# Perceiver block: context low-part residuals shared between the Vector and Pool engines, with query splitting, pair look-ahead matmuls and the last expert additions rescheduled

A Trainium2 kernel in raw Bass, reviewed for correctness before it was run.

## The reference

~~~python
import numpy as np
import jax
import jax.numpy as jnp
def _softmax(x, axis=-1):
    return jax.nn.softmax(x, axis=axis)
def _gelu(x):
    return jax.nn.gelu(x, approximate=True)
def _silu(x):
    return jax.nn.silu(x)
def _sigmoid(x):
    return jax.nn.sigmoid(x)
def _layernorm(x, axis=-1, eps=1e-05):
    m = jnp.mean(x, axis=axis, keepdims=True)
    v = jnp.var(x, axis=axis, keepdims=True)
    return (x - m) / jnp.sqrt(v + eps)
def _scatter_add(tgt, idx, src, axis=0):
    return tgt.at[idx].add(src)
def _segment_sum(src, seg, n):
    return jax.ops.segment_sum(src, seg, n)
kernel_name = 'mk_perceiver_d1_seqx_r4_420608'
def setup_inputs(seed: int=0):
    np.random.seed(seed)
    _w = jnp.asarray
    def _rec_inputs():
        import jax
        import jax.numpy as jnp
        _rk = jax.random.key(seed)
        x = -0.0002928 + 1 * jax.random.normal(jax.random.fold_in(_rk, 1), (1, 256, 256), jnp.float32)
        _lenS = 256 - jax.random.randint(jax.random.fold_in(_rk, 7), (1,), 0, max(1, 256 // 4) + 1, jnp.int32)
        _lenS2 = 4096 - jax.random.randint(jax.random.fold_in(_rk, 8), (1,), 0, max(1, 4096 // 4) + 1, jnp.int32)
        _ctx_768P = jax.random.normal(jax.random.fold_in(_rk, 11), (1, 16, 192), jnp.float32)
        _ctx_768c = jax.random.dirichlet(jax.random.fold_in(_rk, 511), 0.3 * jnp.ones((16,), jnp.float32), (1, 4096))
        _ctx_768t = jnp.einsum('bsk,bkd->bsd', _ctx_768c, _ctx_768P)
        _ctx_768t = _ctx_768t * jax.lax.rsqrt(jnp.mean(jnp.square(_ctx_768t)) + 1e-12) * 0.953939
        ctx_768 = -0.00423632 + 0.9977 * (_ctx_768t + 0.3 * jax.random.normal(jax.random.fold_in(_rk, 611), (1, 4096, 192), jnp.float32))
        return (x, ctx_768)
    x, ctx_768 = _rec_inputs()
    def _L0_xattn_setup():
        import jax, jax.numpy as jnp
        import numpy as np
        B, N, QD = (2, 512, 256)
        CTX_LEN, TCD = (77, 192)
        NUM_PROMPT, PD = (64, 256)
        HEADS, DIM_HEAD = (8, 64)
        INNER = HEADS * DIM_HEAD
        SCALE = DIM_HEAD ** (-0.5)
        key = jax.random.key(seed)
        ks = jax.random.split(key, 10)
        s = lambda *sh: 1.0 / np.sqrt(sh[0])
        return {'x': jax.random.normal(ks[0], (B, N, QD), jnp.float32), 'context': jax.random.normal(ks[1], (B, CTX_LEN, TCD), jnp.float32), 'prompt': jax.random.normal(ks[2], (1, NUM_PROMPT, PD), jnp.float32), 'w_prompt': jax.random.normal(ks[3], (PD, TCD), jnp.float32) * s(PD), 'w_img': jax.random.normal(ks[4], (QD, TCD), jnp.float32) * s(QD), 'w_q': jax.random.normal(ks[5], (QD, INNER), jnp.float32) * s(QD), 'w_k': jax.random.normal(ks[6], (TCD, INNER), jnp.float32) * s(TCD), 'w_v': jax.random.normal(ks[7], (TCD, INNER), jnp.float32) * s(TCD), 'w_out': jax.random.normal(ks[8], (INNER, QD), jnp.float32) * s(INNER), 'b_out': jax.random.normal(ks[9], (QD,), jnp.float32) * 0.01}
    _L0_xattn_all = _L0_xattn_setup()
    _L0_xattn_in = {k: v for k, v in _L0_xattn_all.items() if k in ('prompt', 'w_prompt', 'w_img', 'w_q', 'w_k', 'w_v', 'w_out', 'b_out')}
    del _L0_xattn_all
    def _L0_attn_setup():
        import jax, jax.numpy as jnp
        import numpy as np
        import math
        B, T, C = (2, 512, 256)
        H, L = (16, 64)
        DH = C // H
        DHE = DH // 2
        THETA = 10000.0
        def _rope_cache(t, dim):
            inv_freq = 1.0 / THETA ** (jnp.arange(0, dim, 2, dtype=jnp.float32) / dim)
            freqs = jnp.arange(t, dtype=jnp.float32)[:, None] * inv_freq[None, :]
            emb = jnp.concatenate((freqs, freqs), axis=-1)
            return (jnp.cos(emb), jnp.sin(emb))
        def _apply_rope(x, cos, sin):
            x1 = x[..., 0::2]
            x2 = x[..., 1::2]
            rot = jnp.stack((-x2, x1), axis=-1).reshape(x.shape)
            return x * cos[None, None] + rot * sin[None, None]
        key = jax.random.key(seed)
        ks = jax.random.split(key, 10)
        s = 0.02
        return {'x': jax.random.normal(ks[0], (B, T, C), jnp.float32), 'Wq_down': jax.random.normal(ks[1], (C, H * L), jnp.float32) * s, 'Wk_down': jax.random.normal(ks[2], (C, H * L), jnp.float32) * s, 'Wv_down': jax.random.normal(ks[3], (C, H * L), jnp.float32) * s, 'Wq_up_c': jax.random.normal(ks[4], (L, DHE), jnp.float32) * s, 'Wq_up_e': jax.random.normal(ks[5], (L, DHE), jnp.float32) * s, 'Wk_up_c': jax.random.normal(ks[6], (L, DHE), jnp.float32) * s, 'Wk_up_e': jax.random.normal(ks[7], (L, DHE), jnp.float32) * s, 'Wv_up': jax.random.normal(ks[8], (L, DH), jnp.float32) * s, 'Wc': jax.random.normal(ks[9], (C, C), jnp.float32) * s}
    _L0_attn_all = _L0_attn_setup()
    _L0_attn_in = {k: v for k, v in _L0_attn_all.items() if k in ('Wq_down', 'Wk_down', 'Wv_down', 'Wq_up_c', 'Wq_up_e', 'Wk_up_c', 'Wk_up_e', 'Wv_up', 'Wc')}
    del _L0_attn_all
    def _L0_ffn_setup():
        import jax, jax.numpy as jnp
        import numpy as np
        TOP_K = 2
        def _swiglu_mlp(x, wgu, wd, inter):
            gu = x @ wgu
            a = jax.nn.silu(gu[:, :inter]) * gu[:, inter:]
            return a @ wd
        key = jax.random.key(seed)
        ks = jax.random.split(key, 6)
        H, I, E = (256, 704, 8)
        B, S = (2, 256)
        w = 0.02
        return {'x': jax.random.normal(ks[0], (B, S, H), jnp.float32), 'gate_w': jax.random.normal(ks[1], (H, E), jnp.float32) * w, 'base_wgu': jax.random.normal(ks[2], (H, 2 * I), jnp.float32) * w, 'base_wd': jax.random.normal(ks[3], (I, H), jnp.float32) * w, 'exp_wgu': jax.random.normal(ks[4], (E, H, 2 * I), jnp.float32) * w, 'exp_wd': jax.random.normal(ks[5], (E, I, H), jnp.float32) * w}
    _L0_ffn_all = _L0_ffn_setup()
    _L0_ffn_in = {k: v for k, v in _L0_ffn_all.items() if k in ('gate_w', 'base_wgu', 'base_wd', 'exp_wgu', 'exp_wd')}
    del _L0_ffn_all
    return {'x': x, 'ctx_768': ctx_768, 'L0_xattn_prompt': _L0_xattn_in['prompt'], 'L0_xattn_w_prompt': _L0_xattn_in['w_prompt'], 'L0_xattn_w_img': _L0_xattn_in['w_img'], 'L0_xattn_w_q': _L0_xattn_in['w_q'], 'L0_xattn_w_k': _L0_xattn_in['w_k'], 'L0_xattn_w_v': _L0_xattn_in['w_v'], 'L0_xattn_w_out': _L0_xattn_in['w_out'], 'L0_xattn_b_out': _L0_xattn_in['b_out'], 'L0_attn_Wq_down': _L0_attn_in['Wq_down'], 'L0_attn_Wk_down': _L0_attn_in['Wk_down'], 'L0_attn_Wv_down': _L0_attn_in['Wv_down'], 'L0_attn_Wq_up_c': _L0_attn_in['Wq_up_c'], 'L0_attn_Wq_up_e': _L0_attn_in['Wq_up_e'], 'L0_attn_Wk_up_c': _L0_attn_in['Wk_up_c'], 'L0_attn_Wk_up_e': _L0_attn_in['Wk_up_e'], 'L0_attn_Wv_up': _L0_attn_in['Wv_up'], 'L0_attn_Wc': _L0_attn_in['Wc'], 'L0_ffn_gate_w': _L0_ffn_in['gate_w'], 'L0_ffn_base_wgu': _L0_ffn_in['base_wgu'], 'L0_ffn_base_wd': _L0_ffn_in['base_wd'], 'L0_ffn_exp_wgu': _L0_ffn_in['exp_wgu'], 'L0_ffn_exp_wd': _L0_ffn_in['exp_wd']}
def reference(x, ctx_768, L0_xattn_prompt, L0_xattn_w_prompt, L0_xattn_w_img, L0_xattn_w_q, L0_xattn_w_k, L0_xattn_w_v, L0_xattn_w_out, L0_xattn_b_out, L0_attn_Wq_down, L0_attn_Wk_down, L0_attn_Wv_down, L0_attn_Wq_up_c, L0_attn_Wq_up_e, L0_attn_Wk_up_c, L0_attn_Wk_up_e, L0_attn_Wv_up, L0_attn_Wc, L0_ffn_gate_w, L0_ffn_base_wgu, L0_ffn_base_wd, L0_ffn_exp_wgu, L0_ffn_exp_wd):
    import jax
    import jax.numpy as jnp
    def _L0_xattn_ref(x, context, prompt, w_prompt, w_img, w_q, w_k, w_v, w_out, b_out):
        import jax, jax.numpy as jnp
        import numpy as np
        B, N, QD = (2, 512, 256)
        CTX_LEN, TCD = (77, 192)
        NUM_PROMPT, PD = (64, 256)
        HEADS, DIM_HEAD = (8, 64)
        INNER = HEADS * DIM_HEAD
        SCALE = DIM_HEAD ** (-0.5)
        b, n, _ = x.shape
        q = x @ w_q
        prompt_ctx = jnp.broadcast_to(prompt @ w_prompt, (b, NUM_PROMPT, TCD))
        img_ctx = x @ w_img
        ctx = jnp.concatenate([context, prompt_ctx, img_ctx], axis=1)
        k = ctx @ w_k
        v = ctx @ w_v
        split = lambda t: t.reshape(b, t.shape[1], HEADS, DIM_HEAD).transpose(0, 2, 1, 3)
        qh, kh, vh = (split(q), split(k), split(v))
        sim = jnp.einsum('bhid,bhjd->bhij', qh, kh) * SCALE
        attn = jax.nn.softmax(sim, axis=-1)
        out = jnp.einsum('bhij,bhjd->bhid', attn, vh)
        out = out.transpose(0, 2, 1, 3).reshape(b, n, INNER)
        return out @ w_out + b_out
    def _L0_attn_ref(x, Wq_down, Wk_down, Wv_down, Wq_up_c, Wq_up_e, Wk_up_c, Wk_up_e, Wv_up, Wc):
        import jax, jax.numpy as jnp
        import numpy as np
        import math
        B, T, C = (2, 512, 256)
        H, L = (16, 64)
        DH = C // H
        DHE = DH // 2
        THETA = 10000.0
        def _rope_cache(t, dim):
            inv_freq = 1.0 / THETA ** (jnp.arange(0, dim, 2, dtype=jnp.float32) / dim)
            freqs = jnp.arange(t, dtype=jnp.float32)[:, None] * inv_freq[None, :]
            emb = jnp.concatenate((freqs, freqs), axis=-1)
            return (jnp.cos(emb), jnp.sin(emb))
        def _apply_rope(x, cos, sin):
            x1 = x[..., 0::2]
            x2 = x[..., 1::2]
            rot = jnp.stack((-x2, x1), axis=-1).reshape(x.shape)
            return x * cos[None, None] + rot * sin[None, None]
        b, t, c = x.shape
        q_lat = (x @ Wq_down).reshape(b, t, H, L)
        k_lat = (x @ Wk_down).reshape(b, t, H, L)
        v_lat = (x @ Wv_down).reshape(b, t, H, L)
        q_c = jnp.einsum('bthl,ld->bhtd', q_lat, Wq_up_c)
        q_e = jnp.einsum('bthl,ld->bhtd', q_lat, Wq_up_e)
        k_c = jnp.einsum('bthl,ld->bhtd', k_lat, Wk_up_c)
        k_e = jnp.einsum('bthl,ld->bhtd', k_lat, Wk_up_e)
        v = jnp.einsum('bthl,ld->bhtd', v_lat, Wv_up)
        cos, sin = _rope_cache(t, DHE)
        q = jnp.concatenate([q_c, _apply_rope(q_e, cos, sin)], axis=-1)
        k = jnp.concatenate([k_c, _apply_rope(k_e, cos, sin)], axis=-1)
        scale = 1.0 / math.sqrt(DH)
        scores = jnp.einsum('bhqd,bhkd->bhqk', q, k) * scale
        causal = jnp.tril(jnp.ones((t, t), dtype=bool))
        scores = jnp.where(causal[None, None], scores, -jnp.inf)
        att = jax.nn.softmax(scores, axis=-1)
        y = jnp.einsum('bhqk,bhkd->bhqd', att, v)
        y = y.transpose(0, 2, 1, 3).reshape(b, t, c)
        return y @ Wc
    def _L0_ffn_ref(x, gate_w, base_wgu, base_wd, exp_wgu, exp_wd):
        import jax, jax.numpy as jnp
        import numpy as np
        TOP_K = 2
        def _swiglu_mlp(x, wgu, wd, inter):
            gu = x @ wgu
            a = jax.nn.silu(gu[:, :inter]) * gu[:, inter:]
            return a @ wd
        orig_shape = x.shape
        H = orig_shape[-1]
        I = base_wd.shape[0]
        E = gate_w.shape[1]
        xt = x.reshape(-1, H)
        T = xt.shape[0]
        base_y = _swiglu_mlp(xt, base_wgu, base_wd, I)
        logits = xt @ gate_w
        probs = jax.nn.softmax(logits.astype(jnp.float32), axis=-1)
        topw, topi = jax.lax.top_k(probs, TOP_K)
        topw = topw / jnp.sum(topw, axis=-1, keepdims=True)
        topw = topw.astype(x.dtype)
        cw = jnp.zeros((T, E), x.dtype).at[jnp.arange(T)[:, None], topi].add(topw)
        out = base_y
        for e in range(E):
            ye = _swiglu_mlp(xt, exp_wgu[e], exp_wd[e], I)
            out = out + cw[:, e:e + 1] * ye
        return out.reshape(orig_shape)
    x = x + _L0_xattn_ref(_layernorm(x, axis=-1), ctx_768, L0_xattn_prompt, L0_xattn_w_prompt, L0_xattn_w_img, L0_xattn_w_q, L0_xattn_w_k, L0_xattn_w_v, L0_xattn_w_out, L0_xattn_b_out)
    x = x + _L0_attn_ref(_layernorm(x, axis=-1), L0_attn_Wq_down, L0_attn_Wk_down, L0_attn_Wv_down, L0_attn_Wq_up_c, L0_attn_Wq_up_e, L0_attn_Wk_up_c, L0_attn_Wk_up_e, L0_attn_Wv_up, L0_attn_Wc)
    x = x + _L0_ffn_ref(_layernorm(x, axis=-1), L0_ffn_gate_w, L0_ffn_base_wgu, L0_ffn_base_wd, L0_ffn_exp_wgu, L0_ffn_exp_wd)
    return x
_drawn_inputs = setup_inputs
def setup_inputs(seed=0):
    import zlib
    import numpy as np
    out = dict(_drawn_inputs(seed))
    spreads = {}
    factors = {'L0_xattn_prompt': 8.0,
     'L0_xattn_w_prompt': 8.0,
     'L0_xattn_w_img': 5.908,
     'L0_xattn_b_out': 149.676,
     'L0_attn_Wq_down': 8.0,
     'L0_attn_Wk_down': 8.0,
     'L0_attn_Wv_down': 8.0,
     'L0_attn_Wq_up_c': 8.0,
     'L0_attn_Wq_up_e': 8.0,
     'L0_attn_Wk_up_c': 8.0,
     'L0_attn_Wk_up_e': 8.0,
     'L0_attn_Wv_up': 8.0,
     'L0_attn_Wc': 8.0,
     'L0_ffn_gate_w': 19.116,
     'L0_ffn_exp_wgu': 15.059,
     'L0_ffn_exp_wd': 15.14,
     'L0_ffn_base_wgu': 8.0,
     'L0_ffn_base_wd': 8.0}
    for name, (base, spread) in spreads.items():
        noise = np.random.default_rng([zlib.crc32(name.encode()), seed]).standard_normal(out[name].shape)
        drawn = base * np.exp(spread * noise) if base else spread * noise
        out[name] = jnp.asarray(drawn.astype(out[name].dtype))
    for name, factor in factors.items():
        out[name] = (out[name] * factor).astype(out[name].dtype)
    return out
~~~

## The kernel before

This version passed the check below.

Parts that the change does not touch are left out, as marked.

~~~python
import math
from contextlib import ExitStack
import numpy as np
import concourse.bass as bass
from concourse import mybir
F32 = mybir.dt.float32
F32R = mybir.dt.float32r
ALU = mybir.AluOpType
ACT = mybir.ActivationFunctionType
AX_X = mybir.AxisListType.X
P = 128
T, C = 256, 256
TT, CC = T // P, C // P
D_CTX = 192
REST = D_CTX - P
N_CTX, N_PROMPT = 4096, 64
KEYS = N_CTX + N_PROMPT + T
JT = (KEYS + P - 1) // P
CHUNK = 512
NCH = (KEYS + CHUNK - 1) // CHUNK
XH, XD = 8, 64
PAIRS = XH // 2
AH, AL, AD = 16, 64, 16
AG = AH // 4
WPAD = C + 16
E, I = 8, 704
IFULL, ITAIL = I // P, I % P
ICH = IFULL + 1
EPS = 1e-5
NEG = -1e30
# ... lines 31 to 38 left out
RAW = ((0, 1), (1, 2), (2, 4), (4, 6), (6, 8))
KEYS_AT = {0: NCH - 1} | {4 * c + 3: c for c in range(NCH - 1)}
LOOKS_AT = {}
# ... lines 42 to 45 left out
LAG = 3
VG = [(_jt, min(_jt + 2, JT)) for _jt in range(0, JT, 2)]
# ... lines 48 to 50 left out
def rope_tables():
# ... lines 52 to 57 left out
    for r in range(4):
# ... lines 59 to 61 left out
        tab[swapped, :T] = sin.T * np.tile(np.float32([-1, 1]), half // 2)[:, None]
# ... lines 63 to 66 left out
def perceiver(nc, x, ctxT, promptT, w_prompt, w_img, w_q, w_k, w_v, w_out, b_out, wdT, ups, w_c,
              gate_w, base_wgu, base_wd, exp_wgu, exp_wd, rope, out):
    with ExitStack() as stack:
        sem_of = {}
        def sem(name):
            sem_of[name] = stack.enter_context(nc.semaphore(name))
# ... lines 73 to 80 left out
        def psum(name):
            return stack.enter_context(nc.psum_tensor(name, [P, 512], F32))
# ... lines 83 to 106 left out
        RING = 8
# ... lines 108 to 154 left out
        SLOT = (CC * 2 * I + ICH * C) * 4
# ... lines 156 to 176 left out
        NSLOT = 4
# ... lines 178 to 214 left out
        ST, PJ, PR, PV, DEN = bank[0:3], bank[3], bank[4:6], bank[6], bank[7]
        XT = PR
        x_in, wdt_in, up_in, qw_in, cw_in, kw_in, vw_in, misc_in = (sem(n) for n in (
            "x_in", "wdt_in", "up_in", "qw_in", "cw_in", "kw_in", "vw_in", "misc_in"))
        raw_in = [sem(f"raw_in{i}") for i in range(len(RAW))]
        ffn_in = [sem(f"ffn_in{i}") for i in range(NSLOT)]
        wc_in, wc_zero = sem("wc_in"), sem("wc_zero")
        wout_in = sem("wout_in")
        out_done, tab_in, gsel_ready = sem("out_done"), sem("tab_in"), sem("gsel_ready")
        const_ready, bd_zero, bd_ready = sem("const_ready"), sem("bd_zero"), sem("bd_ready")
        fold_done, fold_out = sem("fold_done"), sem("fold_out")
        ln_ready, sd_ready, xn_ready, xt_done, xt_ready = (
            sem("ln_ready"), sem("sd_ready"), sem("xn_ready"), sem("xt_done"), sem("xt_ready"))
        dchain = sem("dchain")
        qp_done, qh_ready, ql_ready = sem("qp_done"), sem("qh_ready"), sem("ql_ready")
        xc_done = sem("xc_done")
        whi, wlo = sem("whi"), sem("wlo")
        chi, c1lo, c1lo8, crlo = sem("chi"), sem("c1lo"), sem("c1lo8"), sem("crlo")
        vp_done, vp_out = sem("vp_done"), sem("vp_out")
        kp_done, khi, klo = sem("kp_done"), sem("khi"), sem("klo")
        pr_done, pr_max = sem("pr_done"), sem("pr_max")
        dg_ready, mb_done, mb_ready = sem("dg_ready"), sem("mb_done"), sem("mb_ready")
        st_done, mid_ready, e_ready, pv_done = sem("st_done"), sem("mid_ready"), sem("e_ready"), sem("pv_done")
        rden_ready = sem("rden_ready")
        dsp_ready = sem("dsp_ready")
        quad_done = sem("quad_done")
        den_out, pv_out, db_done, ot_ready = sem("den_out"), sem("pv_out"), sem("db_done"), sem("ot_ready")
        xo_done, xb_ready = sem("xo_done"), sem("xb_ready")
        kb_done, k2_ready = sem("kb_done"), sem("k2_ready")
        qk_done, qk_ready, v2_done, v2_ready = sem("qk_done"), sem("qk_ready"), sem("v2_done"), sem("v2_ready")
        s2_done, nb2_ready, p2_ready = sem("s2_done"), sem("nb2_ready"), sem("p2_ready")
        q2_ready, q2m_zero, q2m_ready, mask_ready = sem("q2_ready"), sem("q2m_zero"), sem("q2m_ready"), sem("mask_ready")
        rdx_ready, rt_done, rt_ready = sem("rdx_ready"), sem("rt_done"), sem("rt_ready")
        tp_done, tpa, tpd = sem("tp_done"), sem("tpa"), sem("tpd")
# ... lines 249 to 261 left out
        for i in range(10):
            takes(("fold", i), fold_out, i + 1)
        for n in range(PAIRS * JT):
            takes(("scores", n), mid_ready, n + 1)
            if values_at(n) is not None:
                takes(("values", 1, values_at(n)), vp_out, len(VG) + values_at(n) + 1)
            if n % JT == LAG + 1 and n > JT:
                takes(("den", n // JT - 1), dsp_ready, n // JT)
        takes(("den", PAIRS - 1), ot_ready, PAIRS)
        def st_bank(*what):
            return ST[st_at[what] % 3]
# ... lines 273 to 276 left out
        QP = (PV, DEN)
# ... lines 278 to 281 left out
        ALL = slice(0, P)
        LOOK_ORDER = [(c, k) for j in sorted(LOOKS_AT) for c, k in LOOKS_AT[j]]
        def looked(p, c, k):
            return 4 * NCH * p + (4 * c + k if p == 0 else LOOK_ORDER.index((c, k)))
        def expert(e):
            return (base_wgu, base_wd) if e == 0 else (exp_wgu[e - 1], exp_wd[e - 1])
        def GU(n):
            return bank[n % 6]
        def Y(e, tt):
            return bank[6 + (e + (tt if e == E else 0)) % 2][:, tt * C:(tt + 1) * C]
        def gate_up_pieces(e, main, tail):
            raw = wgu[e % NSLOT]
            return ((raw[:, :, 0:2 * P], main[e % 2][:, :, 0:2 * P]),
                    (raw[:, :, 2 * P:IFULL * P], main[e % 2][:, :, 2 * P:IFULL * P]),
# ... lines 296 to 299 left out
        def _(sp):
# ... lines 301 to 309 left out
            def key_value_weights(i, w, arrived):
                sp.dma_start(wraw[:, 2 * i, :], w[0:P, :]).then_inc(arrived, 16)
                for half in range(2):
                    sp.dma_start(wraw[64 * half:64 * half + REST, 2 * i + 1, :], w[P:D_CTX, :]).then_inc(arrived, 16)
            key_value_weights(0, w_k, kw_in)
            context_in(0)
# ... lines 316 to 337 left out
            for e in range(E + 1):
                s = e % NSLOT
                if e == 0:
                    sp.wait_ge(pv_done, PAIRS * JT)
                    sp.dma_start(tab[:, :], rope).then_inc(tab_in, 16)
                if e >= NSLOT:
# ... lines 344 to 356 left out
        def _(pool):
            pool.memset(ident[:], 0.0).then_inc(const_ready, 1)
            pool.memset(mask[:], 0.0).then_inc(const_ready, 1)
            pool.memset(ones[:], 1.0).then_inc(const_ready, 1)
            pool.memset(epst[:], EPS).then_inc(const_ready, 1)
            for e in range(E):
                pool.memset(iota8[:, e:e + 1], float(e)).then_inc(const_ready, 1)
            pool.wait_ge(const_ready, 4 + E)
            pool.affine_select(out=ident[:, :], in_=ident[:, :], compare_op=ALU.not_equal, fill=1.0, base=0,
                               pattern=[[-1, P]], channel_multiplier=1).then_inc(const_ready, 1)
            pool.affine_select(out=mask[:, P:2 * P], in_=mask[:, P:2 * P], compare_op=ALU.is_ge, fill=NEG, base=0,
                               pattern=[[-1, P]], channel_multiplier=1).then_inc(const_ready, 1)
            for c in range(NCH - 1):
                cols = slice(c * CHUNK, (c + 1) * CHUNK)
                pool.wait_ge(chi, 2 * c + 1)
                pool.tensor_tensor(c1l[:, cols], raw[:, c, 0, :], c1h[:, cols].bitcast(F32),
                                   ALU.subtract).then_inc(c1lo, 1)
            pool.wait_ge(pv_done, PAIRS * JT)
            pool.memset(v2[:, :, C:WPAD], 0.0).then_inc(wc_zero, 1)
            pool.memset(wc[:, :, :], 0.0).then_inc(wc_zero, 1)
            pool.wait_ge(quad_done, quads(PAIRS * JT - 1))
            for r in range(4):
                pool.memset(q2m[:, r, :, :], 0.0).then_inc(q2m_zero, 1)
            pool.wait_ge(wc_zero, 2)
            for r in range(4):
                pool.dma_start(wc[32 * r:32 * r + AD, :, :],
                               w_c.rearrange("(g r d) c -> r d g c", g=AG, r=4)[r]).then_inc(wc_in, 16)
            for e in range(E + 1):
                pool.wait_ge(wdh, e + 1)
                if e >= 2:
                    pool.wait_ge(yd_done, TT * (e - 1))
                pool.tensor_tensor(wd_l[e % 2][:, :, :], wd[e % NSLOT][:, :, :], wd_h[e % 2][:, :, :].bitcast(F32),
                                   ALU.subtract).then_inc(wdl, 1)
        CONST = 6 + E
        @block.scalar
        def _(act):
# ... lines 393 to 405 left out
            def weights_hi(i):
                act.wait_ge((kw_in, vw_in)[i], 48)
                for k, w in enumerate(((wk1h, wkrh), (wv1h, wvrh))[i]):
                    act.activation(w[:, :], wraw[:, 2 * i + k, :], ACT.Copy).then_inc(whi, 1)
            def queries_hi(i):
                act.wait_ge(qp_done, i + 1)
                for h in range(2):
                    for half in range(2):
                        rows, to = slice(64 * h, 64 * h + 64), slice(64 * half, 64 * half + 64)
                        act.activation(of_head(qh, i, h)[to], QP[i][rows, :].rearrange("p (a t) -> p a t", a=2),
                                       ACT.Copy).then_inc(qh_ready, 1)
            def context_hi(c):
                cols = slice(c * CHUNK, c * CHUNK + keys_of(c))
                if c < NCH - 1:
                    act.wait_ge(raw_in[[a <= c < b for a, b in RAW].index(True)], 32)
                    first, rest = raw[:, c, 0, :], raw[0:REST, c, 1, :]
                else:
                    act.wait_ge(xc_done, 1)
                    first, rest = PV[:, 0:keys_of(c)], DEN[0:REST, 0:keys_of(c)]
                act.activation(c1h[:, cols], first, ACT.Copy).then_inc(chi, 1)
                act.activation(cr[0:REST, cols], rest, ACT.Copy).then_inc(chi, 1)
            weights_hi(0)
            queries_hi(0)
            context_hi(0)
            weights_hi(1)
            def values_out(half, g):
                a, b = VG[g]
                act.wait_ge(vp_done, half * len(VG) + g + 1)
                if half == 0:
                    c = min(a // 4, NCH - 2)
                    act.wait_ge(crlo, c + 1)
                    act.wait_ge(c1lo, c + 1)
                ps = st_bank("values", half, g)
                r = rows_of(b - 1)
                act.activation(v[0:r, a:b, :], ps[0:r, 0:256 * (b - a)].rearrange("p (j d) -> p j d", d=4 * XD),
                               ACT.Copy).then_inc(vp_out, 1)
            def keys_hi(p, c, h):
                w = keys_of(c)
                rows = slice(64 * h, 64 * h + 64)
                act.wait_ge(kp_done, place(p, c) + 1)
                act.activation(key_cols(p, h, rows, c * CHUNK, c * CHUNK + w), PJ[rows, 0:w], ACT.Copy).then_inc(khi, 1)
            def mb_copy(p):
                act.wait_ge(mb_done, p + 1)
                if p >= 2:
                    act.wait_ge(mid_ready, JT * (p - 1))
                act.activation(mb[:, p % 2, :], PR[0][:, :], ACT.Copy).then_inc(mb_ready, 1)
            for c in range(NCH):
                if c + 1 < NCH:
                    context_hi(c + 1)
                if c == 1:
                    queries_hi(1)
                keys_hi(0, c, 0)
                keys_hi(0, c, 1)
                for g in range(2 * c, min(2 * c + 2, len(VG))):
                    values_out(0, g)
            for i in range(5):
                w, half = divmod(i, 2)
                act.wait_ge(fold_done, i + 1)
                act.activation(wdt_s[:, w, 2 * half:2 * half + 2, :], st_bank("fold", i)[:, :].rearrange("p (g c) -> p g c", g=2),
                               ACT.Copy).then_inc(fold_out, 1)
            for i, dst in enumerate((weff["q"][:, 0, :], weff["q"][:, 1, :], weff["k"][:, 0, :], weff["k"][:, 1, :],
                                     weff["v"][:, :, :].rearrange("p a c -> p (a c)"))):
                act.wait_ge(fold_done, 5 + i + 1)
                act.activation(dst, st_bank("fold", 5 + i)[:, :], ACT.Copy).then_inc(fold_out, 1)
            mb_copy(0)
            def exp_tile(n):
                r = rows_of(n % JT)
                act.wait_ge(mid_ready, n + 1)
                e = ering[0:r, n % RING, :]
                act.activation(e, e, ACT.Exp, scale=XD ** -0.5).then_inc(e_ready, 1)
            def sums_out(p):
# ... lines 477 to 479 left out
                act.activation(pvs[:, :], PV[:, 0:T], ACT.Copy).then_inc(pv_out, 1)
            for n in range(PAIRS * JT):
                p, j = divmod(n, JT)
                ahead = p + 1 < PAIRS
                if j == 0 and p:
                    mb_copy(p)
                if j == 0 and ahead:
                    keys_hi(p + 1, NCH - 1, 0)
                    keys_hi(p + 1, NCH - 1, 1)
                if ahead and j and j % 4 == 0:
                    keys_hi(p + 1, j // 4 - 1, 0)
                exp_tile(n)
                if ahead and j and j % 4 == 0:
                    keys_hi(p + 1, j // 4 - 1, 1)
                if values_at(n) is not None:
                    values_out(1, values_at(n))
                if j == LAG - 1 and p:
                    sums_out(p - 1)
                if j == LAG + 1 and p:
                    act.wait_ge(db_done, p)
                    act.activation(rden[:, :], st_bank("den", p - 1)[:, 0:T], ACT.Copy).then_inc(dsp_ready, 1)
            sums_out(PAIRS - 1)
            def gate_up_hi(e, k):
                if k == 0:
                    act.wait_ge(ffn_in[e % NSLOT], 64 * (e // NSLOT + 1))
                    if e >= 2:
                        act.wait_ge(gu_done, ICH * (e - 1))
                raw, part = gate_up_pieces(e, gu_h, gt_h)[k]
                act.activation(part, raw, ACT.Copy).then_inc(guh, 1)
            load_table(ACT.Sqrt)
            act.wait_ge(pv_done, PAIRS * JT)
            for m, src in ((mask4[:, :, :], mask[:, P:2 * P].rearrange("p (a k) -> p a k", a=1).broadcast_to([P, 4, P])),
                           (mask2[:, :, :], mask[:, :].rearrange("p (a k) -> p a k", a=1).broadcast_to([P, 2, 2 * P])),
# ... lines 513 to 555 left out
            for e in range(E + 1):
                for i in range(ICH):
                    n = e * ICH + i
                    act.wait_ge(gu_done, n + 1)
                    if n >= 2:
                        act.wait_ge(hid_ready, n - 1)
                    rows, to = (slice(0, P), slice(0, P)) if i < IFULL else (slice(0, ITAIL), slice(ITAIL, P))
                    act.activation(sg[to, n % 2, :], GU(n)[rows, 0:T], ACT.Silu).then_inc(sg_ready, 1)
                    if i < 3 and e < E:
                        gate_up_hi(e + 1, i)
                    if i == (3 if e < E else 0):
                        if e >= 2:
                            act.wait_ge(yd_done, TT * (e - 1))
                        act.activation(wd_h[e % 2][:, :, :], wd[e % NSLOT][:, :, :], ACT.Copy).then_inc(wdh, 1)
                    if e == 1 and i == 4:
                        act.wait_ge(ng_ready, 1)
                        for tt in range(TT):
                            act.activation(ex[:, tt, :], lg[:, tt, :], ACT.Exp, bias=ng[:, tt:tt + 1]).then_inc(ex_ready, 1)
        @block.vector
        def _(dve):
# ... lines 576 to 580 left out
            def layernorm(n, src, xn, added=None, added_done=None):
# ... lines 582 to 587 left out
                for tt in range(TT):
                    dve.wait_ge(sd_ready, TT * n + tt + 1)
                    link(dve.reciprocal(rs[:, tt:tt + 1], sd[:, tt:tt + 1]))
                    dve.tensor_scalar(xn[:, tt, :], src[:, tt, :], ag[:, tt, 0:1], rs[:, tt:tt + 1],
                                      ALU.subtract, ALU.mult).then_inc(xn_ready, 1)
            for bd in (bdq, bdk, bdv):
                dve.memset(bd[:], 0.0).then_inc(bd_zero, 1)
# ... lines 595 to 599 left out
            def weights_lo(i):
                for k, (w, h) in enumerate((((wk1l, wk1h), (wkrl, wkrh)), ((wv1l, wv1h), (wvrl, wvrh)))[i]):
                    dve.wait_ge(whi, 2 * i + k + 1)
                    dve.tensor_tensor(w[:, :], wraw[:, 2 * i + k, :], h[:, :].bitcast(F32), ALU.subtract).then_inc(wlo, 1)
            def queries_lo(i, k):
                h, half = divmod(k, 2)
                rows, to = slice(64 * h, 64 * h + 64), slice(64 * half, 64 * half + 64)
                dve.wait_ge(qh_ready, 4 * i + 4)
                dve.tensor_tensor(of_head(ql, i, h)[to], QP[i][rows, :].rearrange("p (a t) -> p a t", a=2),
                                  of_head(qh, i, h)[rows].bitcast(F32), ALU.subtract).then_inc(ql_ready, 1)
            def context_lo(c):
                w = keys_of(c)
                cols = slice(c * CHUNK, c * CHUNK + w)
                dve.wait_ge(chi, 2 * c + 2)
                rest = raw[0:REST, c, 1, :] if c < NCH - 1 else DEN[0:REST, 0:w]
                dve.tensor_tensor(cr[REST:P, cols], rest, cr[0:REST, cols].bitcast(F32), ALU.subtract).then_inc(crlo, 1)
                if c == NCH - 1:
                    dve.tensor_tensor(c1l[:, cols], PV[:, 0:w], c1h[:, cols].bitcast(F32), ALU.subtract).then_inc(c1lo8, 1)
            weights_lo(0)
            context_lo(0)
            weights_lo(1)
            def keys_lo(p, c, h):
                w = keys_of(c)
                rows, other = slice(64 * h, 64 * h + 64), slice(64 - 64 * h, 128 - 64 * h)
                lo, hi = c * CHUNK, c * CHUNK + w
                dve.wait_ge(khi, 2 * place(p, c) + h + 1)
                dve.tensor_tensor(key_cols(p, h, other, lo, hi), PJ[rows, 0:w],
                                  key_cols(p, h, rows, lo, hi).bitcast(F32), ALU.subtract).then_inc(klo, 1)
            def look_max(p, c, k):
                dve.wait_ge(pr_done, looked(p, c, k) + 1)
                dve.tensor_reduce(mx[:, k, c:c + 1], PR[k % 2][:, 0:keys_of(c)], AX_X, ALU.max).then_inc(pr_max, 1)
            def pair_max(p):
                dve.wait_ge(pr_max, 4 * NCH * (p + 1))
                link(dve.tensor_reduce(m4[:, p % 2, :], mx[:, :, :], AX_X, ALU.max))
                if p:
                    dve.wait_ge(mb_done, p)
                for k in range(4):
                    dve.tensor_scalar(diag[:, k * P:(k + 1) * P], ident[:, :], m4[:, p % 2, k:k + 1], None,
                                      ALU.mult).then_inc(dg_ready, 1)
            def up_projections():
                dve.wait_ge(const_ready, CONST)
                dve.wait_ge(up_in, 16 * 10)
                for bd in (bdq, bdk):
                    for k in range(2):
                        dst = bd[:, :, 16:24].rearrange("p h (m two) -> p h m two", two=2)
                        src = bd[:, :, 8:16].rearrange("p h (m two) -> p h m two", two=2)
                        dve.tensor_copy(dst[:, :, :, k], src[:, :, :, 1 - k]).then_inc(bd_ready, 1)
                dve.tensor_copy(onesr[:, :], ones[:, :]).then_inc(gsel_ready, 1)
            for c in range(NCH):
                if c + 1 < NCH:
                    context_lo(c + 1)
                if c < 2:
                    for k in range(2 * c, 2 * c + 2):
                        queries_lo(0, k)
                elif c < 6:
                    queries_lo(1, c - 2)
                elif c == 6:
                    up_projections()
                if c >= 1:
                    look_max(0, c - 1, 0)
                keys_lo(0, c, 0)
                keys_lo(0, c, 1)
                if c >= 1:
                    for k in range(1, 4):
                        look_max(0, c - 1, k)
            for k in range(4):
                look_max(0, NCH - 1, k)
            pair_max(0)
            dve.wait_ge(misc_in, 32)
            dve.wait_ge(xn_ready, TT)
            for tt in range(TT):
                link(dve.tensor_tensor(xs[:, tt, :], xs[:, tt, :], bb[:, :], ALU.add))
            def sub_tile(n):
# ... lines 673 to 681 left out
                dve.tensor_tensor(ering[0:r, n % RING, :], st_bank("scores", n)[0:r, :], mb[0:r, p % 2, :],
                                  ALU.subtract).then_inc(mid_ready, 1)
            def den_copy(p):
                dve.wait_ge(quad_done, quads(JT * (p + 1) - 1))
# ... lines 686 to 688 left out
            def invert(p, part):
# ... lines 690 to 693 left out
                if part < 3:
                    ins.then_inc(rden_ready, 1)
                else:
                    link(ins)
                    dve.wait_ge(rden_ready, 3 * (p + 1))
                    dve.wait_ge(pv_out, p + 1)
                    dve.tensor_tensor(ot[:, p, :], pvs[:, :], rden[:, :], ALU.mult).then_inc(ot_ready, 1)
            def normalise_last():
                p = PAIRS - 1
                dve.wait_ge(db_done, p + 1)
                for tt in range(TT):
# ... lines 705 to 708 left out
                    dve.tensor_tensor(ot[:, p, q], pvs[:, q], rden[:, q], ALU.mult).then_inc(ot_ready, 1)
            for n in range(PAIRS * JT):
                p, j = divmod(n, JT)
                sub_tile(n)
                if p + 1 < PAIRS:
                    if j in (1, 2):
                        keys_lo(p + 1, NCH - 1, j - 1)
                    if j and j % 4 == 0:
                        keys_lo(p + 1, j // 4 - 1, 0)
                    if j == 32 or (j > 4 and j % 4 == 1 and j < 32):
# ... lines 719 to 742 left out
            def gate_up_lo(e, k):
# ... lines 744 to 747 left out
                dve.tensor_tensor(part, raw, gate_up_pieces(e, gu_h, gt_h)[k][1].bitcast(F32),
                                  ALU.subtract).then_inc(gul, 1)
            def bank_maxima(b):
                heads, w = heads_of(b)
# ... lines 752 to 782 left out
            dve.wait_ge(xh_ready, 1)
            dve.tensor_tensor(xl[:, 0, :], XT[0][:, 0:T], xh[:, 0, :].bitcast(F32), ALU.subtract).then_inc(xl_ready, 1)
            dve.wait_ge(xh_ready, 2)
            dve.tensor_tensor(xl[:, 1, :], XT[1][:, 0:T], xh[:, 1, :].bitcast(F32), ALU.subtract).then_inc(xl_ready, 1)
            def router_logits():
                dve.wait_ge(lg_done, 1)
# ... lines 789 to 808 left out
            def hidden(e, i):
                n = e * ICH + i
                dve.wait_ge(sg_ready, n + 1)
                if i == 0 and e >= 2:
                    dve.wait_ge(yd_done, TT * (e - 1))
                h = hid[:, n % 2, :]
                if i < IFULL:
                    link(dve.tensor_tensor(h, GU(n)[:, T:2 * T], sg[:, n % 2, :], ALU.mult))
                    link(dve.tensor_copy(hid_h[e % 2][:, i, :], h))
                    dve.tensor_tensor(hid_l[e % 2][:, i, :], h, hid_h[e % 2][:, i, :].bitcast(F32),
                                      ALU.subtract).then_inc(hid_ready, 1)
                else:
                    h, hi = h[0:ITAIL], hid_h[e % 2][0:ITAIL, i, :]
                    link(dve.tensor_tensor(h, GU(n)[ITAIL:P, 0:T], sg[ITAIL:P, n % 2, :], ALU.mult))
                    link(dve.tensor_copy(hi, h))
                    dve.tensor_tensor(hid_h[e % 2][ITAIL:P, i, :], h, hi.bitcast(F32), ALU.subtract).then_inc(hid_ready, 1)
            def add_expert(e):
                if e:
                    dve.wait_ge(acc_ready, TT * e)
                for tt in range(TT):
                    dve.wait_ge(yd_done, TT * e + (tt + 1 if e == E else TT))
                    y = Y(e, tt)
                    if e == 0:
                        dve.tensor_tensor(acc[:, tt, :], y, xs[:, tt, :], ALU.add).then_inc(acc_ready, 1)
                    else:
                        dve.scalar_tensor_tensor(out=acc[:, tt, :], in0=y, scalar=cw[:, tt, e - 1:e],
                                                 in1=acc[:, tt, :], op0=ALU.mult, op1=ALU.add).then_inc(acc_ready, 1)
            for e in range(E + 1):
                for i in range(ICH):
                    hidden(e, i)
                    if i < 3 and e < E:
                        gate_up_lo(e + 1, i)
                    if i == 3 and e >= 2:
                        add_expert(e - 2)
                    if e == 1 and i == 3:
                        router_logits()
                    if e == 2 and i == 2:
                        router_weights()
            add_expert(E - 1)
            add_expert(E)
        @block.tensor
        def _(pe):
            mm = pe.matmul
            def transposed(n, xn):
                for tt in range(TT):
                    pe.wait_ge(xn_ready, TT * n + tt + 1)
                    for ct in range(CC):
                        ins = pe.transpose(XT[ct][:, tt * P:(tt + 1) * P], xn[:, tt, ct * P:(ct + 1) * P], ident[:, :])
# ... lines 857 to 861 left out
            pe.wait_ge(xt_ready, CC)
            for p in range(PAIRS):
                for ct in range(CC):
                    ins = mm(QP[p // 2][:, (p % 2) * T:(p % 2 + 1) * T], wq[:, ct, p * P:(p + 1) * P], xnT0[:, ct, :],
# ... lines 866 to 868 left out
            def last_context():
                pe.wait_ge(ql_ready, 8)
                pe.wait_ge(cw_in, 48)
                for ps, lo, n in ((PV, 0, P), (DEN, P, REST)):
                    for o, w, rhs, width in ((0, wprm, prm, N_PROMPT), (N_PROMPT, wimg, xnT0, T)):
                        for ct in range(CC):
# ... lines 875 to 881 left out
            def values(half, g):
                a, b = VG[g]
                st_wait("values", half, g)
                ps = st_bank("values", half, g)
                cols = slice(half * 4 * XD, (half + 1) * 4 * XD)
                for jt in range(a, b):
                    r = rows_of(jt)
                    keys = slice(jt * P, jt * P + r)
                    o = ps[0:r, (jt - a) * 256:(jt - a) * 256 + 256]
                    terms = ((c1h, wv1h), (c1h, wv1l), (c1l, wv1h), (cr, wvrh), (cr, wvrl))
                    for t, (s, w) in enumerate(terms):
                        ins = mm(o, s[:, keys], w[:, cols], start=(t == 0), stop=(t == len(terms) - 1))
                ins.then_inc(vp_done, 1)
            def keys(p, c):
                w = keys_of(c)
                chunk = slice(c * CHUNK, c * CHUNK + w)
                cols = slice(p * P, (p + 1) * P)
                if place(p, c):
                    pe.wait_ge(khi, 2 * place(p, c))
                    pe.wait_ge(klo, 2 * place(p, c))
                terms = ((wk1h, c1h), (wk1h, c1l), (wk1l, c1h), (wkrh, cr), (wkrl, cr))
                for t, (s, m) in enumerate(terms):
                    ins = mm(PJ[:, 0:w], s[:, cols], m[:, chunk], start=(t == 0), stop=(t == len(terms) - 1))
                ins.then_inc(kp_done, 1)
            def look(p, c, k):
                h, qt = divmod(k, 2)
                i = looked(p, c, k)
                pe.wait_ge(khi, 2 * place(p, c) + h + 1)
                pe.wait_ge(klo, 2 * place(p, c) + h + 1)
                if i >= 2:
                    pe.wait_ge(pr_max, i - 1)
                if p and i == 4 * NCH * p:
                    pe.wait_ge(mb_ready, p)
                mm(PR[k % 2][:, 0:keys_of(c)], qh[:, 2 * p + h, qt * P:(qt + 1) * P],
# ... lines 916 to 919 left out
            def fold(i):
# ... lines 921 to 925 left out
                if i < 4:
                    w, half = divmod(i, 2)
                    for k in range(4 * half, 4 * half + 4):
                        o = ps[64 * (k % 2):64 * (k % 2) + 64, (k // 2 % 2) * C:(k // 2 % 2 + 1) * C]
                        ins = mm(o, (bdq, bdk)[w][:, :, :].rearrange("p h d -> p (h d)"), wdt_s[:, w, k, :], start=True, stop=True)
                elif i == 4:
                    for k in range(8):
                        o = ps[32 * (k % 4):32 * (k % 4) + 32, (k // 4) * C:(k // 4 + 1) * C]
                        ins = mm(o, bdv[:, :, :].rearrange("p h d -> p (h d)"), wdt_s[:, 2, k, :], start=True, stop=True)
                else:
                    w, ct = divmod(i - 5, 2)
                    pe.wait_ge(fold_out, (2, 2, 4, 4, 5)[i - 5])
                    for b in range(4):
                        g, c = (b, ct) if i < 9 else (b % 2, b // 2)
                        ins = pe.transpose(ps[:, b * P:(b + 1) * P], wdt_s[:, w, g, c * P:(c + 1) * P], ident[:, :])
                ins.then_inc(fold_done, 1)
            pe.wait_ge(wlo, 2)
            for c in range(NCH):
                if c == NCH - 2:
                    last_context()
                pe.wait_ge(crlo, c + 1)
                if c < NCH - 1:
                    pe.wait_ge(c1lo, c + 1)
                else:
                    pe.wait_ge(c1lo8, 1)
                keys(0, c)
                if c == 0:
                    pe.wait_ge(wlo, 4)
                else:
                    if c == 1:
                        pe.wait_ge(qh_ready, 4)
                    look(0, c - 1, 0)
                values(0, 2 * c)
                if c >= 1:
                    look(0, c - 1, 1)
                if 2 * c + 1 < len(VG):
                    values(0, 2 * c + 1)
                if c >= 1:
                    look(0, c - 1, 2)
                    look(0, c - 1, 3)
            pe.wait_ge(gsel_ready, 5)
            for k in range(4):
                look(0, NCH - 1, k)
                fold(k)
            fold(4)
# ... lines 971 to 985 left out
            def attend(n):
                p, jt = divmod(n, JT)
                r = rows_of(jt)
                pe.wait_ge(e_ready, n + 1)
                if jt == 0 and p:
                    pe.wait_ge(pv_out, p)
                if p == 2:
# ... lines 993 to 999 left out
                if jt % 4 == 3 or jt == JT - 1:
                    if jt == 3 and p:
                        pe.wait_ge(den_out, p)
                    for t in range(jt - jt % 4, jt + 1):
# ... lines 1004 to 1009 left out
                pe.wait_ge(den_out, p + 1)
                for h in range(2):
                    ins = mm(st_bank("den", p)[64 * h:64 * h + 64, 0:T], gsel[:, :], den[:, h * T:(h + 1) * T],
                             start=True, stop=True)
                ins.then_inc(db_done, 1)
            for n in range(PAIRS * JT):
                p, j = divmod(n, JT)
                scores(n)
                if values_at(n) is not None:
                    values(1, values_at(n))
                if j == LAG + 1 and p:
                    spread_den(p - 1)
                if p + 1 < PAIRS:
                    if j in KEYS_AT:
                        keys(p + 1, KEYS_AT[j])
                    for c, k in LOOKS_AT.get(j, ()):
                        look(p + 1, c, k)
                if j == 0 and p:
                    spread_max(p)
                if n >= LAG:
                    attend(n - LAG)
            for n in range(PAIRS * JT - LAG, PAIRS * JT):
                attend(n)
            spread_den(PAIRS - 1)
            pe.wait_ge(wout_in, 16)
            for tt in range(TT):
                for p in range(PAIRS):
                    pe.wait_ge(ot_ready, p + 1 if p + 1 < PAIRS else PAIRS + tt)
                    ins = mm((PJ, DEN)[tt][:, 0:C], ot[:, p, tt * P:(tt + 1) * P], wout[:, p, :],
                             start=(p == 0), stop=(p == PAIRS - 1))
                ins.then_inc(xo_done, 1)
            transposed(1, xn)
            pe.wait_ge(xt_ready, CC + 1)
            pe.wait_ge(xt1_ready, 1)
            for i, (nm, g0) in enumerate((("k", 0), ("k", 2), ("q", 0), ("q", 2))):
                for g in (g0, g0 + 1):
                    for ct in range(CC):
# ... lines 1047 to 1061 left out
            for b in range(12):
                heads, w = heads_of(b)
                r, qt = b % 4, 0 if b < 4 else 1
                if b < 4:
                    pe.wait_ge(*((q2_ready, r // 2 + 1) if r % 2 == 0 else (q2m_ready, r // 2 + 1)))
                elif b < 8:
                    pe.wait_ge(v2_ready, 1)
                else:
                    pe.wait_ge(p2_ready, b - 8 + 1)
                o = bank[S2_BANK[b]]
                m = mask4[:, :, :] if b < 4 else mask2[:, :, :]
                mm(o[:, :], identr[:, :], m.rearrange("p a k -> p (a k)"), start=True, stop=False)
                for i, h in enumerate(heads):
# ... lines 1075 to 1082 left out
            def transpose_bank(b):
                pe.wait_ge(p2_ready, (b if b >= 4 else b + 4) + 1)
                if 4 <= b < 8:
                    pe.wait_ge(p2_ready, b + 4 + 1)
# ... lines 1087 to 1190 left out
TP_BY_ACT = (3, 5, 7, 9, 11)
TP_BANK = [4 + b for b in range(4)] + [b for b in range(4)] + [4 + b for b in range(4)]
# ... lines 1193 to 1197 left out
BLOCK_AT = {}
# ... lines 1199 to 1202 left out
def kernel(**inputs):
# ... lines 1204 to 1221 left out
    ap = {k: nc.dram_tensor(k, a.shape, F32, kind="ExternalInput").ap() for k, a in arrays.items()}
    out = nc.dram_tensor("out", (T, C), F32, kind="ExternalOutput").ap()
# ... lines 1224 to 1229 left out
~~~

## The change

The change takes work off the Vector engine in the first key/value phase. The Pool engine now computes the low-order residual of the 64 remaining context rows for chunks 1 to 7, beside the residual it already computes, while the Vector engine keeps chunk 0 and the projected last chunk under a semaphore of its own. The query hi/lo splits move later so that the first keys come out sooner. In the attention loop the look-ahead score matmuls go behind `attend`, and in the last FFN trip the pending expert is added right after the first hidden tile.

~~~diff
--- before.py
+++ after.py
@@ -229,8 +229,9 @@
         qp_done, qh_ready, ql_ready = sem("qp_done"), sem("qh_ready"), sem("ql_ready")
         xc_done = sem("xc_done")
         whi, wlo = sem("whi"), sem("wlo")
         chi, c1lo, c1lo8, crlo = sem("chi"), sem("c1lo"), sem("c1lo8"), sem("crlo")
+        crlo_v = sem("crlo_v")
         vp_done, vp_out = sem("vp_done"), sem("vp_out")
         kp_done, khi, klo = sem("kp_done"), sem("khi"), sem("klo")
         pr_done, pr_max = sem("pr_done"), sem("pr_max")
         dg_ready, mb_done, mb_ready = sem("dg_ready"), sem("mb_done"), sem("mb_ready")
@@ -370,8 +371,12 @@
                 cols = slice(c * CHUNK, (c + 1) * CHUNK)
                 pool.wait_ge(chi, 2 * c + 1)
                 pool.tensor_tensor(c1l[:, cols], raw[:, c, 0, :], c1h[:, cols].bitcast(F32),
                                    ALU.subtract).then_inc(c1lo, 1)
+                if c:
+                    pool.wait_ge(chi, 2 * c + 2)
+                    pool.tensor_tensor(cr[REST:P, cols], raw[0:REST, c, 1, :], cr[0:REST, cols].bitcast(F32),
+                                       ALU.subtract).then_inc(crlo, 1)
             pool.wait_ge(pv_done, PAIRS * JT)
             pool.memset(v2[:, :, C:WPAD], 0.0).then_inc(wc_zero, 1)
             pool.memset(wc[:, :, :], 0.0).then_inc(wc_zero, 1)
             pool.wait_ge(quad_done, quads(PAIRS * JT - 1))
@@ -424,17 +429,16 @@
                     first, rest = PV[:, 0:keys_of(c)], DEN[0:REST, 0:keys_of(c)]
                 act.activation(c1h[:, cols], first, ACT.Copy).then_inc(chi, 1)
                 act.activation(cr[0:REST, cols], rest, ACT.Copy).then_inc(chi, 1)
             weights_hi(0)
-            queries_hi(0)
             context_hi(0)
             weights_hi(1)
             def values_out(half, g):
                 a, b = VG[g]
                 act.wait_ge(vp_done, half * len(VG) + g + 1)
                 if half == 0:
                     c = min(a // 4, NCH - 2)
-                    act.wait_ge(crlo, c + 1)
+                    act.wait_ge(*((crlo, c) if c else (crlo_v, 1)))
                     act.wait_ge(c1lo, c + 1)
                 ps = st_bank("values", half, g)
                 r = rows_of(b - 1)
                 act.activation(v[0:r, a:b, :], ps[0:r, 0:256 * (b - a)].rearrange("p (j d) -> p j d", d=4 * XD),
@@ -451,12 +455,14 @@
                 act.activation(mb[:, p % 2, :], PR[0][:, :], ACT.Copy).then_inc(mb_ready, 1)
             for c in range(NCH):
                 if c + 1 < NCH:
                     context_hi(c + 1)
-                if c == 1:
+                if c == 2:
                     queries_hi(1)
                 keys_hi(0, c, 0)
                 keys_hi(0, c, 1)
+                if c == 0:
+                    queries_hi(0)
                 for g in range(2 * c, min(2 * c + 2, len(VG))):
                     values_out(0, g)
             for i in range(5):
                 w, half = divmod(i, 2)
@@ -611,9 +617,9 @@
                 w = keys_of(c)
                 cols = slice(c * CHUNK, c * CHUNK + w)
                 dve.wait_ge(chi, 2 * c + 2)
                 rest = raw[0:REST, c, 1, :] if c < NCH - 1 else DEN[0:REST, 0:w]
-                dve.tensor_tensor(cr[REST:P, cols], rest, cr[0:REST, cols].bitcast(F32), ALU.subtract).then_inc(crlo, 1)
+                dve.tensor_tensor(cr[REST:P, cols], rest, cr[0:REST, cols].bitcast(F32), ALU.subtract).then_inc(crlo_v, 1)
                 if c == NCH - 1:
                     dve.tensor_tensor(c1l[:, cols], PV[:, 0:w], c1h[:, cols].bitcast(F32), ALU.subtract).then_inc(c1lo8, 1)
             weights_lo(0)
             context_lo(0)
@@ -645,17 +651,17 @@
                         src = bd[:, :, 8:16].rearrange("p h (m two) -> p h m two", two=2)
                         dve.tensor_copy(dst[:, :, :, k], src[:, :, :, 1 - k]).then_inc(bd_ready, 1)
                 dve.tensor_copy(onesr[:, :], ones[:, :]).then_inc(gsel_ready, 1)
             for c in range(NCH):
-                if c + 1 < NCH:
+                if c + 1 == NCH - 1:
                     context_lo(c + 1)
-                if c < 2:
-                    for k in range(2 * c, 2 * c + 2):
+                if 1 <= c < 3:
+                    for k in range(2 * c - 2, 2 * c):
                         queries_lo(0, k)
-                elif c < 6:
-                    queries_lo(1, c - 2)
-                elif c == 6:
-                    up_projections()
+                elif 3 <= c < 7:
+                    queries_lo(1, c - 3)
+                    if c == 6:
+                        up_projections()
                 if c >= 1:
                     look_max(0, c - 1, 0)
                 keys_lo(0, c, 0)
                 keys_lo(0, c, 1)
@@ -837,9 +843,9 @@
                 for i in range(ICH):
                     hidden(e, i)
                     if i < 3 and e < E:
                         gate_up_lo(e + 1, i)
-                    if i == 3 and e >= 2:
+                    if i == (3 if e < E else 0) and e >= 2:
                         add_expert(e - 2)
                     if e == 1 and i == 3:
                         router_logits()
                     if e == 2 and i == 2:
@@ -942,9 +948,9 @@
             pe.wait_ge(wlo, 2)
             for c in range(NCH):
                 if c == NCH - 2:
                     last_context()
-                pe.wait_ge(crlo, c + 1)
+                pe.wait_ge(*((crlo_v, 1 + c // (NCH - 1)) if c in (0, NCH - 1) else (crlo, c)))
                 if c < NCH - 1:
                     pe.wait_ge(c1lo, c + 1)
                 else:
                     pe.wait_ge(c1lo8, 1)
@@ -1021,14 +1027,15 @@
                     spread_den(p - 1)
                 if p + 1 < PAIRS:
                     if j in KEYS_AT:
                         keys(p + 1, KEYS_AT[j])
-                    for c, k in LOOKS_AT.get(j, ()):
-                        look(p + 1, c, k)
                 if j == 0 and p:
                     spread_max(p)
                 if n >= LAG:
                     attend(n - LAG)
+                if p + 1 < PAIRS:
+                    for c, k in LOOKS_AT.get(j, ()):
+                        look(p + 1, c, k)
             for n in range(PAIRS * JT - LAG, PAIRS * JT):
                 attend(n)
             spread_den(PAIRS - 1)
             pe.wait_ge(wout_in, 16)
~~~

## The check

The check is the build for the chip, then a run in the instruction-level simulator with its race detector on. The run must end, and the outputs must be finite and agree with the reference within bounds. The ways it can end:

A. it passes
B. a data race: two accesses to the same memory (SBUF, PSUM or DRAM) that nothing orders, a PSUM bank conflict among them
C. a semaphore race: a wait that different increments can meet, or an increment or clear that is not ordered with a wait and can change what the wait sees
D. deadlock or hang: instructions wait on each other for ever, whether the build finds the cycle, the simulator stops, or the run times out
E. NaN or inf turns up in an output or on the way
F. wrong values: finite, but they differ from the reference by more than the check allows
G. a read of memory that was never written or still holds another tile's data, or an access out of bounds
H. the build refuses the kernel: no space, an operand or instruction that the hardware rules do not allow, or a check of the builder such as low-precision accumulation
I. the chip stops the program with an error

## The review, before the run

Sizes: KEYS = 4416, JT = 35, NCH = 9, the last chunk has 320 keys, PAIRS = 4, E = 8.

**Counts on `crlo` and `crlo_v`.** Pool increments `crlo` once for each c = 1..7, so `crlo >= c` means chunk c is done. DVE increments `crlo_v` for chunk 0 and then chunk 8. PE waits for `crlo_v` 1 at c = 0, `crlo` c at 1..7, and `1 + 8 // 8` = 2 at c = 8. `context_lo` is called only for 0 and, at c = 7, for 8. Each semaphore has one incrementing engine, so no wait can be met by a different increment.

**`raw` against `v`.** The waits in `values_out` suggest that `v` lies over `raw`. For chunk c the readers of `raw` are ACT itself, Pool's `c1l` and the `cr` residual. The new wait `(crlo, c) if c else (crlo_v, 1)` plus `c1lo, c + 1` covers both halves. Groups at a = 32 and 34 clamp to c = 7 and need `crlo` 7, which is reached.

**Pool's new instruction.** `pool.wait_ge(chi, 2 * c + 2)` orders it after ACT's write of `cr[0:REST]` and, through ACT's `raw_in` wait, after the load. Both inputs start at partition 0 with shape [64, 512]; the output starts at 64. Pool already writes the similar residual `c1l`. No Pool instruction reads what this one wrote. It has no PSUM operand, since chunk 8 stays on DVE.

This is the place that deserves the least trust. It is the only visible Pool operation whose output partitions differ from its input partitions. The Trainium skill's GPSIMD Engine Reference gives each core its own 16 partitions. The DVE form did the same shift, and nothing shown forbids it on Pool.

**Startup cycles.** ACT does `context_hi(0)`, `weights_hi(1)`, `context_hi(1)`, then `keys_hi(0, 0, *)`. Those need `keys(0, 0)`, which needs only `wlo` 2, `crlo_v` 1 and `c1lo` 1. `queries_hi(0)` follows and raises `qh_ready` to 4. PE first needs that at c = 1, and DVE at its c = 1. `queries_hi(1)` at c = 2 gives 8, and DVE needs it at c = 3. All eight `queries_lo` calls happen: 0,1 at c = 1, 2,3 at c = 2, then one each at c = 3..6. `ql_ready` 8 is therefore reached before PE's `last_context` at c = 7. `up_projections` still runs once, at c = 6.

**PV and DEN banks.** ACT's `queries_hi(0)` reads PV; DVE's reads wait for `qh_ready` 4. While ACT reads DEN at c = 2, DVE can only be in PV. `last_context` overwrites both after `ql_ready` 8. PE leaves c = 8's wait only after DVE's `crlo_v` 2 and `c1lo8` 1, which follow `chi` 18. No two engines meet in one bank and quadrant.

**Looks behind `attend`.** `look(p+1)` at step n now also follows `attend(n-3)`, which needs `exp_tile(n-3)` and so `sub_tile(n-3)`. With three ST banks `scores(n)` already forces at least that `sub_tile`. `spread_den` at j = 4 still precedes that step's looks, so its dependency on DVE is unchanged. A look at j = 0 would have waited for `mb_ready` ahead of `spread_max` in the old order, and that version ran; so none sits there. Relative look order, `looked` indices and the `pr_max, i - 1` guard on PR are unchanged. Key chunks are overwritten only after a `kp_done` from a later PE instruction.

**Last expert.** At e = 8, `add_expert(6)` waits for `yd_done` 14, exactly what `hidden(8, 0)` has already waited for. `acc_ready` 12 is DVE's own. Y(6) is bank 6, and GU uses banks 0 to 5. An earlier read there only frees the bank sooner.

**Numerics.** The same subtraction into the same tile, so no change is expected. Each `cr` column is written before PE reads it.

**Residual.** A hidden wait on the old `crlo` total of 9 would hang, but all visible uses were converted.

Chances: A 84%, B 4%, C 1%, D 4%, E 0.5%, F 2%, G 0.5%, H 3.5%, I 0.5%.

Forecast: A

## The result

The version failed with a data race.

~~~text
RaceCondition: Serialization hazard (Pool instruction with Q7 core 4 writing SBUF partitions 64-79 then Pool instruction with Q7 core 0 writing SBUF partitions 64-79): the earlier instruction is Pool instruction #21 and engine Pool is only synchronized with Pool instructions through #19 when the current instruction issues; two Q7 cores both reading, or both writing, the same 16 SBUF partitions at the same time can corrupt data and hang the Pool engine (seen on trn2 hardware). Make the Pool engine wait for the earlier instruction's completion before it issues the current one.
Earlier instruction:
I-285 :  PL TensorTensor wait:S[chi]>=3 out=[dt.float32r@c1l_52_set+512:[[4416, 128], [1, 512]]] in=[dt.float32@raw_106_set+1024:[[8192, 128], [1, 512]], dt.float32@c1h_51_set+512:[[4416, 128], [1, 512]]] op=AluOpType.subtract  update:S[c1lo]++1
Current instruction:
I-287 :  PL TensorTensor wait:S[chi]>=4 out=[dt.float32r@cr_53_set+283136:[[4416, 64], [1, 512]]] in=[dt.float32@raw_106_set+1536:[[8192, 64], [1, 512]], dt.float32@cr_53_set+512:[[4416, 64], [1, 512]]] op=AluOpType.subtract  update:S[crlo]++1
~~~

## The repair

A later version passed the same check. Against the failing version:

~~~diff
--- before.py
+++ after.py
@@ -364,22 +364,25 @@
                 pool.memset(iota8[:, e:e + 1], float(e)).then_inc(const_ready, 1)
             pool.wait_ge(const_ready, 4 + E)
             pool.affine_select(out=ident[:, :], in_=ident[:, :], compare_op=ALU.not_equal, fill=1.0, base=0,
                                pattern=[[-1, P]], channel_multiplier=1).then_inc(const_ready, 1)
             pool.affine_select(out=mask[:, P:2 * P], in_=mask[:, P:2 * P], compare_op=ALU.is_ge, fill=NEG, base=0,
                                pattern=[[-1, P]], channel_multiplier=1).then_inc(const_ready, 1)
             for c in range(NCH - 1):
                 cols = slice(c * CHUNK, (c + 1) * CHUNK)
                 pool.wait_ge(chi, 2 * c + 1)
+                if c >= 2:
+                    pool.wait_ge(crlo, c - 1)
                 pool.tensor_tensor(c1l[:, cols], raw[:, c, 0, :], c1h[:, cols].bitcast(F32),
                                    ALU.subtract).then_inc(c1lo, 1)
                 if c:
                     pool.wait_ge(chi, 2 * c + 2)
+                    pool.wait_ge(c1lo, c + 1)
                     pool.tensor_tensor(cr[REST:P, cols], raw[0:REST, c, 1, :], cr[0:REST, cols].bitcast(F32),
                                        ALU.subtract).then_inc(crlo, 1)
             pool.wait_ge(pv_done, PAIRS * JT)
             pool.memset(v2[:, :, C:WPAD], 0.0).then_inc(wc_zero, 1)
             pool.memset(wc[:, :, :], 0.0).then_inc(wc_zero, 1)
             pool.wait_ge(quad_done, quads(PAIRS * JT - 1))
             for r in range(4):
                 pool.memset(q2m[:, r, :, :], 0.0).then_inc(q2m_zero, 1)
             pool.wait_ge(wc_zero, 2)
~~~

## Which parts matter

Each of these was run through the same check:

- only the part of the repair at lines 373 to 373 (from `pool.tensor_tensor(c1l[:, cols], raw[:, c, 0, :], c1h[:, cols].bitcast`) of the failing version: failed with a data race, as before
- only the part of the repair at lines 377 to 377 (from `pool.tensor_tensor(cr[REST:P, cols], raw[0:REST, c, 1, :], cr[0:REST, `) of the failing version: failed with a data race, as before

## Why

**The fault.** The change put a second Pool subtraction into the loop, directly behind the old one:

`pool.tensor_tensor(c1l[:, cols], raw[:, c, 0, :], c1h[:, cols].bitcast(F32), ALU.subtract)`
`pool.tensor_tensor(cr[REST:P, cols], raw[0:REST, c, 1, :], cr[0:REST, cols].bitcast(F32), ALU.subtract)`

The first runs on all 128 partitions, and each Pool core writes its own sixteen. The second reads partitions 0-63 and writes 64-127. The message has Q7 core 0 writing 64-79, so its result lands four cores further on. Cores 0-3 then write the partitions that cores 4-7 write in the first instruction.

No byte is shared, because `c1l` and `cr` are placed at different addresses. The hazard is two cores writing the same 16-partition group at one time.

**The trip.** I-285 waits for `S[chi]>=3`, which is `2 * c + 1` at c = 1, and its output starts at column 512. I-287 waits for `S[chi]>=4`, and its output offset is 283136 = 64 * 4416 + 512, which is partition 64, column 512. This is the first trip with the new instruction.

**What orders the two.** Nothing does. Program order on Pool does not hold the cores together. Core 0 can finish its share of `c1l` and begin `cr` while core 4 still writes its share of `c1l`. The wait `pool.wait_ge(chi, 2 * c + 2)` concerns ScalarE only, and `context_hi(1)` runs before any `values_out`, so it waits for no Pool result of that chunk.

**The reverse direction.** Between `cr` of one trip and `c1l` of the next, cores 4-7 can start `c1l` while cores 0-3 still write 64-127. At c = 2 the wait is `chi` 5. ScalarE issues `context_hi(2)` after `values_out` of its trip 0, which waited for `vp_done`, `crlo_v` 1 and `c1lo` 1; the PE trip behind that `vp_done` waits for no `crlo`. None of these covers `cr` of chunk 1.

**The repair.**
- `pool.wait_ge(c1lo, c + 1)` before `cr`: at trip c, `c1l` of chunks 0..c has completed. This removes the printed pair.
- `if c >= 2: pool.wait_ge(crlo, c - 1)` before `c1l`: `crlo` counts chunks 1..c-1, so the previous trip's `cr` has completed. This removes the reverse pair. At c = 1 no `cr` precedes it, so no wait is needed.

Each wait on its own still failed with a data race, so both are needed. With only the first-placed wait (before `c1l`), trip 1 is unchanged and the printed pair stays. With only the wait before `cr`, the pair left by the code is `cr` against the next `c1l`. The messages of those two runs are not printed.

The waits cure the fault rather than silence the check. The Trainium skill's GPSIMD Engine Reference says that an instruction completes when all eight cores are done and their writes have landed, and that completion gates whatever waits on its semaphore. Both waits are for earlier instructions of Pool itself, so they add no cycle.

The other parts of the change have nothing to do with it: the `crlo_v` split, the later `queries_hi`, the looks behind `attend` and the earlier `add_expert`. The passing version keeps them all.

Not settled: which wait gave the "through #19" in the message. Moving this subtraction back to VectorE should also remove the hazard (not run).

## On a chip

Yes: the tool message says that two Q7 cores writing the same 16 partitions at once can corrupt data and hang the Pool engine, and that this was seen on trn2 hardware. The GPSIMD page supports the overlap itself, since a core starts the next Pool instruction as soon as its own share is done. How often this kernel would be hit is not shown.

## The review in hindsight

The review named the right instruction as "the place that deserves the least trust" and even noted that each core has its own 16 partitions. It then asked only whether a partition shift is allowed: "nothing shown forbids it on Pool".

The step that fell short is taking "No Pool instruction reads what this one wrote." as enough. The sentence is true, but relying on it assumes that only a read of another core's output needs ordering between Pool instructions. The review does not compare the two writes, which go to different tensors.

Working out the cores would have shown the overlap. Input 0-63 belongs to cores 0-3 and output 64-127 is the home of cores 4-7, while `c1l[:, cols]` just before and just after has cores 4-7 writing there. The only waits between them were on `chi`, which ScalarE increments. That core 0 writes 64-79 here, and that the overlap of writes is itself a hazard, come from the tool message; the GPSIMD page gives only the stale-read form, so the case was harder to close from reading than to suspect. At 4% for B the suspicion was dropped too early.

The semaphore counts, startup order and bank checks agree with the repaired version, which keeps those lines and passes.

## What to carry to other kernels

When elementwise work moves from VectorE to Pool, check its input partitions and its output partitions. Work out which Q7 core reads and which writes each 16-partition group, and compare with the Pool instructions before and after it, even where the tensors differ; the message names two cores both reading a group as well as both writing it. Program order on Pool does not keep the cores in step, so where two cores can meet in a group, put a wait on the earlier instruction's completion semaphore. In a loop, guard both directions: here either wait without the other still failed.
